# A change to a kernel

A Trainium2 kernel in raw Bass. Each change is traced through the code before it is run; then its result is given, and at the end why.

## The inputs

The reference program's inputs, by name, type and shape:

~~~text
x: float32 [32, 100, 256]
ctx_2048: float32 [32, 1444, 256]
mask_BxS2_ik0: int32 [32, 1444]
g_xattn: float32 [1]
g_ffn: float32 [1]
L0_xattn_Wq: float32 [256, 256]
L0_xattn_bq: float32 [256]
L0_xattn_Wk: float32 [256, 256]
L0_xattn_bk: float32 [256]
L0_xattn_Wv: float32 [256, 256]
L0_xattn_bv: float32 [256]
L0_xattn_Wo: float32 [256, 256]
L0_xattn_bo: float32 [256]
L0_xattn_ln_gamma: float32 [256]
L0_xattn_ln_beta: float32 [256]
L0_xattn_residual_scale: float32 []
L0_ffn_w1: float32 [704, 256]
L0_ffn_w2: float32 [704, 256]
L0_ffn_w3: float32 [256, 704]
~~~

## The kernel

This version passes the check below. Parts that the changes do not touch are left out, as marked.

~~~python
from contextlib import ExitStack
import numpy as np
import concourse.bass as bass
from concourse import mybir
class Batch:
    def __init__(self, n, pair, par):
        self.n, self.pair, self.par = n, pair, par
    def plus(self, d):
        return Batch(self.n + d, self.pair + (self.par + d) // 2, (self.par + d) % 2)
class Steps:
    def __init__(self, *names):
        self.names = names
    def after(self, batch, name):
        return batch.n * len(self.names) + (self.names.index(name) + 1)
def whole(n):
    return Batch(n, n // 2, n % 2)
def flamingo_block(nc, x, ctxT, maskT, g_xattn, g_ffn, wqT, bq, wkT, bk, wvT, bv, woT, bo,
                   gamma, beta, res_scale, w1T, w2T, w3T, out):
    f32, f32r = mybir.dt.float32, mybir.dt.float32r
    bf16, i32 = mybir.dt.bfloat16, mybir.dt.int32
    ALU, ACT, AX = mybir.AluOpType, mybir.ActivationFunctionType, mybir.AxisListType
    NB, S, H = x.shape
    T = ctxT.shape[2]
    F = w1T.shape[1]
    P = 128
    KT = H // P
# ... lines 27 to 30 left out
    PW = 2 * S
    NT = -(-T // P)
    TT = -(-T // NT)
    TL = [min(TT, T - n * TT) for n in range(NT)]
    NCH = 3
    TPC = NT // NCH
    CW = TPC * TT
    CL = [sum(TL[TPC * u:TPC * (u + 1)]) for u in range(NCH)]
    STEPS = 4
# ... lines 40 to 43 left out
    FH = F // 2
    FT = -(-F // P)
    FL = F - (FT - 1) * P
    ACC = list(range(9))
    DIRECT = [n for n in range(NT) if n not in ACC]
    EPS = 1e-5
    QMAX = 127.0
    MAGIC = 12582912.0
    CLIP = 50.0
    E_LO, E_HI = float(np.exp(-CLIP)), float(np.exp(CLIP))
    FMAX = float(np.finfo(np.float32).max)
    INF_TO = 10000.0
# ... lines 56 to 58 left out
    with es:
        def sb(name, shape, dt=f32):
            return es.enter_context(nc.sbuf_tensor(name, shape, dt))
        def bank(name):
            return es.enter_context(nc.psum_tensor(name, [P, 512], f32))
        def sem(name):
            return es.enter_context(nc.semaphore(name))
# ... lines 66 to 72 stand in the diff
        wv_hi, wv_lo = sb("wv_hi", [P, KT, H], f32r), sb("wv_lo", [P, KT, H], f32r)
        bq_c, bk_c, bv_c = sb("bq_c", [P, KT]), sb("bk_c", [P, KT]), sb("bv_c", [P, KT])
        scal_row = sb("scal_row", [1, 4])
        tanh_row = sb("tanh_row", [1, 4])
        scal = sb("scal", [P, 4])
        gamma_t, beta_t, bo_t = sb("gamma_t", [P, H]), sb("beta_t", [P, H]), sb("bo_t", [P, H])
        w12q = sb("w12q", [P, KT, 2 * F], bf16)
        w3q = sb("w3q", [P, FT, H], bf16)
        wabs, wmean, wscale = sb("wabs", [P, 3]), sb("wmean", [P, 3]), sb("wscale", [P, 3])
        k_tanh, k_y = sb("k_tanh", [P, 1]), sb("k_y", [P, 1])
        hi_all = sb("hi_all", [TT, NT, NB])
        x_in = [sb(f"x_in{i}", [S, H]) for i in range(2)]
        x_res = [sb(f"x_res{i}", [S, H]) for i in range(2)]
        xn = sb("xn", [S, H])
        stat, mv = sb("stat", [S, 6]), sb("mv", [S, 2])
# ... lines 88 to 96 stand in the diff
        c_hi = [sb(f"c_hi{i}", [P, KT, CW], f32r) for i in range(2)]
        c_lo = [sb(f"c_lo{i}", [P, KT, CW], f32r) for i in range(2)]
# ... lines 99 to 105 left out
        zt, oT = sb("zt", [P, KT, S]), sb("oT", [P, KT, S])
        dl = sb("dl", [S, H])
        dstat, dmv = sb("dstat", [S, 6]), sb("dmv", [S, 2])
        d_ve, d_rstd, d_r = sb("d_ve", [S, 1]), sb("d_rstd", [S, 1]), sb("d_r", [S, 1])
        dn_p, x1 = sb("dn", [P, H]), sb("x1", [S, H])
        dn = dn_p[0:S, :]
        x2n, x2r = dl, dn
        x2q = sb("x2q", [S, H], bf16)
        tiny = sb("tiny", [S, 12])
        x2T = sb("x2T", [P, KT, S], bf16)
        th_p, gs_p, us_p = sb("th", [P, F]), sb("gs", [P, F]), sb("us", [P, F])
        th, gs, us = th_p[0:S, :], gs_p[0:S, :], us_p[0:S, :]
        hq = sb("hq", [S, F], bf16)
        hT = sb("hT", [P, FT, S], bf16)
        y_out = sb("y_out", [S, H])
# ... lines 121 to 126 left out
        mb = bank("mb")
        pvb, zb = bank("pvb"), bank("zb")
        mb16 = mb[:, :].bitcast(bf16)
        s_load = sem("s_load")
        s_setp, s_setv = sem("s_setp"), sem("s_setv")
        s_seta, s_sett = sem("s_seta"), sem("s_sett")
        waited = sem("waited")
        x_loaded = [sem(f"x_loaded{i}") for i in range(2)]
        c_loaded = [sem(f"c_loaded{i}") for i in range(2)]
        q_stacked = [sem(f"q_stacked{i}") for i in range(2)]
        k_stacked = [sem(f"k_stacked{u}") for u in range(NCH)]
        stored = sem("stored")
        sc_ready, exp_done = sem("sc_ready"), sem("exp_done")
        clip_done, pv_done = sem("clip_done"), sem("pv_done")
        pe_ctx, pe_x, pe_post = sem("pe_ctx"), sem("pe_x"), sem("pe_post")
# ... lines 142 to 147 stand in the diff
        CTX = Steps(*(f"{w}{u}{i}" for u in range(NCH) for w in ("k", "v") for i in range(2)))
        KE = Steps(*(f"{u}{o}" for u in range(NCH) for o in range(KT)))
        VE = Steps(*(f"{u}{i}" for u in range(NCH) for i in range(2)))
# ... lines 151 to 171 stand in the diff
                SETV[n] = i + 1
# ... lines 173 to 183 stand in the diff
                sp.dma_start(dst, src).then_inc(s_load, 16)
            def load_x(b):
                sp.dma_start(x_in[b.par][:, :], x[bass.ds(b.n, 1), :, :].rearrange("o s h -> (o s) h")
                             ).then_inc(x_loaded[b.par], 16)
            def load_c(b, u):
                slot, _n = c_slot(b, u)
                src = ctxT[bass.ds(b.n, 1), :, u * CW:u * CW + CL[u]]
# ... lines 191 to 197 stand in the diff
                                     src[QR * j:QR * (j + 1), :, :, :].rearrange("p k a s -> p k (a s)").bitcast(f32)
                                     ).then_inc(q_stacked[b.par], 16)
            def stack_k(b, u):
                slot, _n = c_slot(b, u)
                sp.wait_ge(k_lo_done, KE.after(b, f"{u}{KT - 1}"))
                for j in range(NQ):
                    for part, src in enumerate((k_hi, k_hi, k_lo)):
                        sp.dma_start(k_st[u][QR * part:QR * (part + 1), :, j, 0:CL[u]].bitcast(f32),
# ... lines 206 to 212 stand in the diff
            load_c(whole(0), 1)
            for dst, src in ((wk, wkT), (wv, wvT), (wq, wqT), (wo, woT)):
                load(dst[:, :, :], src.rearrange("(k p) n -> p k n", p=P))
# ... lines 216 to 239 left out
            sp.wait_ge(split_done, SPLIT.after(whole(0), "lo2"))
            load_c(whole(1), 1)
            stack_k(whole(0), 2)
            def batch(b, nxt, nxt2, prev2):
                if nxt2:
                    sp.wait_ge(pool_x, X_P.after(b, "res"))
                    load_x(b.plus(2))
# ... lines 247 to 257 stand in the diff
                    load_c(b.plus(2), 0)
                if nxt:
                    sp.wait_ge(sc_ready, SCORE.after(b, 2 * STEPS * TPC - 1))
                    stack_k(b.plus(1), 1)
                if nxt2:
                    sp.wait_ge(split_done, SPLIT.after(b.plus(1), "lo2"))
                    load_c(b.plus(2), 1)
                if nxt:
                    sp.wait_ge(sc_ready, SCORE.after(b, 3 * STEPS * TPC - 1))
                    stack_k(b.plus(1), 2)
# ... lines 268 to 278 left out
            sp.wait_ge(stored, 16 * NB)
        @block.gpsimd
        def _(pool):
            nc.gpsimd.memset(e_sb[2][:, (FT - 1) * H:FT * H], 0.0)
            nc.gpsimd.memset(acc[:, (NT - 1) * NB:NT * NB], 0.0).then_inc(s_setp, 1)
            nc.gpsimd.memset(identf[:, :], 0.0)
# ... lines 285 to 293 stand in the diff
                                        pattern=[[-1, P]], channel_multiplier=1).then_inc(s_setp, 1)
            def mask_of(b):
                pool.wait_ge(s_setv, SETV["hi_all"])
                if b.par is not None and not isinstance(b.n, int) or b.n >= 2:
                    pool.wait_ge(clip_done, TILE.after(b.plus(-2), NT - 1))
                nc.gpsimd.tensor_copy(hi_b[b.par][:, :],
# ... lines 300 to 306 stand in the diff
                if older:
                    pool.wait_ge(dve_post, D_V.after(b.plus(-2), "x1"))
                nc.gpsimd.tensor_tensor(x_res[b.par][:, :], x_in[b.par][:, :], beta_t[0:S, :], ALU.add
                                        ).then_inc(pool_x, 1)
            def add_up(b, n):
                pool.wait_ge(clip_done, TILE.after(b, n))
                a = acc
                if n == ACC[1]:
                    if not isinstance(b.n, int) or b.n >= 1:
                        pool.wait_ge(pv_done, TILE.after(b.plus(-1), NT - 1))
                    nc.gpsimd.tensor_tensor(a[:, :], e_sb[ACC[0] % NE][0:TT, :], e_sb[n % NE][0:TT, :], ALU.add
                                            ).then_inc(pool_acc, 1)
                else:
# ... lines 320 to 328 stand in the diff
                    x_rstd_of(b.plus(1))
                for n in range(NT):
# ... lines 331 to 339 stand in the diff
            x_rstd_of(whole(0))
            residual(whole(0), False)
            batch(whole(0), True, False)
            with pool.Fori(0, (NB - 2) // 2) as i:
# ... lines 344 to 351 stand in the diff
            nc.scalar.activation(tanh_row[:, 0:2], scal_row[:, 0:2], ACT.Tanh).then_inc(s_seta, 1)
            def exps(b, n, k):
                q = n * STEPS + k
                act.wait_ge(sc_ready, SCORE.after(b, q))
# ... lines 356 to 386 left out
            def ctx_item(b, w):
                u, r = divmod(w, 4)
                if r < 2:
# ... lines 390 to 398 stand in the diff
            def ffn_up(b, i):
# ... lines 400 to 430 stand in the diff
            def sv(name, ins):
                done.append(name)
                ins.then_inc(s_setv, 1)
            def sw(name):
                dve.wait_ge(s_setv, SETV[name])
            V = nc.vector
            dve.wait_ge(s_load, 16 * NLOAD)
            dve.wait_ge(s_setp, 4)
            for i, cols in enumerate((KT * F, KT * F, FT * H)):
                sv(f"absum{i}", V.tensor_reduce(wabs[:, i:i + 1], e_sb[i][:, 0:cols], AX.X, ALU.add,
# ... lines 441 to 446 stand in the diff
            sv("wv_hi", V.tensor_copy(wv_hi[:, :, :], wv[:, :, :]))
            sw("wk_hi")
            sv("wk_lo", V.tensor_tensor(wk_lo[:, :, :], wk[:, :, :], wk_hi[:, :, :].bitcast(f32), ALU.subtract))
            sw("wv_hi")
            sv("wv_lo", V.tensor_tensor(wv_lo[:, :, :], wv[:, :, :], wv_hi[:, :, :].bitcast(f32), ALU.subtract))
# ... lines 452 to 455 left out
            sv("scal", V.tensor_copy(scal[:, :], mb[:, 0:4]))
# ... lines 457 to 474 left out
            for i, (w, cols, dst) in enumerate((
                    ("w1", KT * F, w12q[:, :, 0:F]), ("w2", KT * F, w12q[:, :, F:2 * F]), ("w3", FT * H, w3q[:, :, :]))):
                src = e_sb[i][:, 0:cols]
# ... lines 478 to 482 left out
                sv(w + "c", V.tensor_scalar(dst, src.rearrange("p (k n) -> p k n", k=k), 1.0, None, ALU.min))
            assert done == setup
# ... lines 485 to 508 stand in the diff
                if not (isinstance(b.n, int) and 3 * b.n + u < 2):
# ... lines 510 to 515 stand in the diff
            def k_rest(b, u, o):
                slot, n = c_slot(b, u)
# ... lines 518 to 522 left out
            def clip(b, n):
                dve.wait_ge(exp_done, SCORE.after(b, STEPS * (n + 1) - 1))
                if n == 0:
# ... lines 526 to 532 stand in the diff
                dve.wait_ge(dve_x, X_V.after(b, name))
            def x_stats(b):
# ... lines 535 to 714 stand in the diff
            batch(whole(1), True, True, False)
            batch(whole(2), True, True, True)
# ... lines 717 to 735 stand in the diff
            pe.wait_ge(s_load, 16 * NLOAD)
            pe.wait_ge(s_setp, 4)
            pe.wait_ge(s_seta, 1)
            pe.wait_ge(s_setv, SETV["rs2"])
            T_.matmul(mb[:, 0:4], ones[0:1, :], tanh_row[0:1, :], start=True, stop=True)
            T_.matmul(mb[:, 8:11], ones[:, :], wabs[:, :], start=True, stop=True).then_inc(s_sett, 1)
# ... lines 742 to 807 left out
            def v_item(b, u, i, half):
# ... lines 809 to 812 left out
                t0 = (2 * i + half) * TT
# ... lines 814 to 820 left out
            def ctx_item(b, w, half):
                u, r = divmod(w, 4)
                if r < 2:
                    k_item(b, u, r, half)
# ... lines 825 to 838 stand in the diff
                                         start=k == 0, stop=k == KT - 1)
                last.then_inc(pe_x, 1)
            def delta(b):
                pe.wait_ge(dve_post, D_V.after(b, "oT"))
                for k in range(KT):
                    last = T_.matmul(mb[0:S, 0:H], oT[:, k, :], wo[:, k, :], start=k == 0, stop=k == KT - 1)
                last.then_inc(pe_post, 1)
            def x2_turn(b):
                pe.wait_ge(dve_post, D_V.after(b, "x2q"))
                for k in range(KT):
                    last = T_.transpose(mb16[:, k * S:(k + 1) * S], x2q[:, k * P:(k + 1) * P], identb[0:S, 0:S])
                last.then_inc(pe_post, 1)
            def up(b, i, second):
# ... lines 852 to 858 stand in the diff
                for k in range(KT):
                    last = T_.matmul(mb[0:S, 0:FH], x2T[:, k, :], w12q[:, k, c0:c0 + FH],
                                     start=k == 0, stop=k == KT - 1)
                last.then_inc(pe_post, 1)
            def h_turn(b):
                pe.wait_ge(dve_post, D_V.after(b, "hq"))
                for k in range(FT):
                    m = P if k < FT - 1 else FL
# ... lines 867 to 873 stand in the diff
                last.then_inc(pe_post, 1)
            def batch(b, own, nxt, prev, prev2):
                c, d = b.plus(1), b.plus(-1)
                first = not prev
                for n in range(NT):
# ... lines 879 to 899 left out
                    scores(b, n, 2)
# ... lines 901 to 926 stand in the diff
            for w in range(NT):
                ctx_item(b0, w, 0)
# ... lines 929 to 935 left out
            e = whole(NB - 1)
            batch(e, True, False, True, True)
# ... lines 938 to 945 stand in the diff
                up(e, i, 0)
# ... lines 947 to 976 left out
~~~

## The check

Each version is built for the chip and then run in the instruction-level simulator with its race detector on. The run must end, and the outputs must be finite and agree with the reference within bounds. A version can fail by a data race, a semaphore race, a deadlock, NaN or inf, wrong values, a read of memory that it has not written, or a refusal by the build. The simulator fills memory that was never written with NaN and refuses most reads of bytes that still belong to an earlier tile. The race detector takes semaphore waits and drains, with what follows from them, as order. Queue order serves between TensorE's matmuls and transposes, except in the row-tile case below; on another engine it does not order a compute instruction's write after an earlier compute instruction's read, whatever the distance. It also counts as data races, when nothing orders them, two engines on one PSUM bank and 32-partition quadrant, reads included; two matmuls from different row tiles of one tiling mode into one bank and quadrant; and two Pool instructions in which different Q7 cores both read or both write the same 16 partitions, the cores being counted from each operand's start partition. A wait on an engine's compute instruction covers its earlier compute instructions. Most reads of SBUF or PSUM bytes last written under another tensor's name are refused, padding included.

## Change 1, to the kernel above

~~~diff
--- before.py
+++ after.py
@@ -66,7 +66,6 @@
         identf, identb = sb("identf", [P, P]), sb("identb", [P, P], bf16)
         ones = sb("ones", [P, P])
         ones_den = sb("ones_den", [P, QR])
-        big_pos, big_neg = sb("big_pos", [P, H]), sb("big_neg", [P, H])
         submask = sb("submask", [P, 2])
         wq, wo = sb("wq", [P, KT, H]), sb("wo", [P, KT, H])
         wk_hi, wk_lo = sb("wk_hi", [P, KT, H], f32r), sb("wk_lo", [P, KT, H], f32r)
@@ -88,9 +87,8 @@
         x_ve, x_rstd = sb("x_ve", [S, 1]), sb("x_rstd", [S, 1])
         minus_half = sb("minus_half", [S, 1])
         xnT = sb("xnT", [P, KT, S])
-        qf, q_hi, q_lo = sb("qf", [P, KT, S]), sb("q_hi", [P, KT, S]), sb("q_lo", [P, KT, S])
-        n_pos = sb("n_pos", [P, H])
-        n_gt, n_lt = sb("n_gt", [P, H], i32), sb("n_lt", [P, H], i32)
+        bqm = sb("bqm", [P, KT, 2])
+        bd = sb("bd", [P, KT, 2, S])
         bd_hi, bd_lo = sb("bd_hi", [P, KT, 2, S], f32r), sb("bd_lo", [P, KT, 2, S], f32r)
         q_st = [sb(f"q_st{i}", [3 * QR, KT, NQ, PW], f32r) for i in range(2)]
         c_in = [sb(f"c_in{i}", [P, KT, CW]) for i in range(2)]
@@ -142,6 +140,7 @@
         split_done, k_lo_done = sem("split_done"), sem("k_lo_done")
         k_hi_done, v_done, act_post = sem("k_hi_done"), sem("v_done"), sem("act_post")
         dve_x, dve_post = sem("dve_x"), sem("dve_post")
+        act_x, result_done = sem("act_x"), sem("result_done")
         pool_x, pool_acc, pool_post = sem("pool_x"), sem("pool_acc"), sem("pool_post")
         CLEAN = ("gt", "lt", "pos", "nan", "put_gt", "put_lt")
         SPLIT = Steps(*(f"{p}{u}" for u in range(NCH) for p in ("hi", "lo")))
@@ -151,21 +150,25 @@
         TILE = Steps(*range(NT))
         SCORE = Steps(*range(NT * STEPS))
         ACCS = Steps(*ACC[1:])
-        X_V = Steps("stats", "aggr", "var", "xn", "pos", "nan", "xnT", "bq0", "bq1",
-                    *(f"q_{c}" for c in CLEAN), "q_hi", "q_lo", "h0", "h1", "l0", "l1")
-        X_P = Steps("mask", "rstd", "res")
+        X_V = Steps("stats", "aggr", "xn", "hi", "lo")
+        X_A = Steps("xnT", *(f"bd{k}{a}" for k in range(KT) for a in range(2)))
+        X_P = Steps("mask", "var", "rstd", "res")
         X_T = Steps("xT", "q")
-        D_V = Steps("z0", "z1", "p0", "p1", "rz", "oT", "dl", *(f"d_{c}" for c in CLEAN),
-                    "stats", "aggr", "var", "r", "dn", "dg", "x1", "stats2", "aggr2", "var2", "x2n",
-                    "amax", "aclip", "arec", "ainv", "ct", "cu", "as", "round", "x2q", "x2T",
-                    "ha0", "hb0", "ha1", "hb1", "hmax", "hclip", "hrec", "cy", "hs",
-                    "hround", "hq", "hTa", "hTb", "out")
-        D_P = Steps("rstd", "rstd2")
+        D_V = Steps("z0", "p0", "z1", "p1", "rz", "oT", "dl", "stats", "aggr", "dg", "x1", "stats2", "aggr2",
+                    "x2n", "amax", "ainv", "as", "round", "x2q",
+                    "ha0", "hb0", "ha1", "hb1", "hmax", "hinv", "hs", "hround", "hq", "cy")
+        D_P = Steps("var", "rstd", "r", "var2", "rstd2", "ct", "cu")
         D_T = Steps("delta", "x2T", "g0", "u0", "g1", "u1", "hT", "y")
-        D_A = Steps("t0", "g0", "u0", "t1", "g1", "u1")
+        D_A = Steps("x2T", "t0", "g0", "u0", "t1", "g1", "u1", "hTa", "hTb")
+        NLOAD = 4 + 3 + 3 + 3 + 2 + 2 + 2
+        def c_slot(b, u):
+            g = b.plus(u)
+            before = 3 * b.pair + (3 * b.par + u) // 2
+            return g.par, before
         SETV = {}
         def setup_names():
-            names = ["absum0", "absum1", "absum2", "submask", "bvb0", "bvb1", "wk_hi", "wv_hi", "wk_lo", "wv_lo",
+            names = ["absum0", "absum1", "absum2", "submask", "bqm00", "bqm01", "bqm10", "bqm11", "bvb0", "bvb1",
+                     "wk_hi", "wv_hi", "wk_lo", "wv_lo",
                      "rs", "rs2", "scal", "gamma", "beta", "bo", "mean", "mclip", "recip",
                      "kt", "ky", "m1", "hi_all", *(f"{w}{s}" for w in ("w1", "w2", "w3") for s in "abc")]
             for i, n in enumerate(names):
@@ -173,11 +176,6 @@
             return names
         setup = setup_names()
         block = es.enter_context(nc.Block())
-        NLOAD = 4 + 3 + 3 + 3 + 2 + 2 + 2
-        def c_slot(b, u):
-            g = b.plus(u)
-            before = 3 * b.pair + (3 * b.par + u) // 2
-            return g.par, before
         @block.sync
         def _(sp):
             def load(dst, src):
@@ -191,7 +189,7 @@
                 sp.dma_start(c_in[slot][:, :, 0:CL[u]], src.rearrange("o (k p) t -> p (o k) t", p=P)
                              ).then_inc(c_loaded[slot], 16)
             def stack_q(b):
-                sp.wait_ge(dve_x, X_V.after(b, "l1"))
+                sp.wait_ge(dve_x, X_V.after(b, "lo"))
                 for j in range(NQ):
                     for part, src in enumerate((bd_hi, bd_lo, bd_hi)):
                         sp.dma_start(q_st[b.par][QR * part:QR * (part + 1), :, j, :].bitcast(f32),
@@ -206,7 +204,7 @@
                                      src[slot][QR * j:QR * (j + 1), :, 0:CL[u]].bitcast(f32)
                                      ).then_inc(k_stacked[u], 16)
             def store(b):
-                sp.wait_ge(dve_post, D_V.after(b, "out"))
+                sp.wait_ge(result_done, b.n + 1)
                 sp.dma_start(out[bass.ds(b.n, 1), :, :].rearrange("o s h -> (o s) h"), y_out[:, :]).then_inc(stored, 16)
             load_x(whole(0))
             load_c(whole(0), 0)
@@ -247,11 +245,12 @@
                 if nxt:
                     sp.wait_ge(split_done, SPLIT.after(b.plus(1), "lo0"))
                     load_c(b.plus(1), 2)
+                if nxt:
+                    sp.wait_ge(sc_ready, SCORE.after(b, STEPS * TPC - 1))
+                    stack_k(b.plus(1), 0)
                 if prev2:
                     store(b.plus(-2))
                 if nxt:
-                    sp.wait_ge(sc_ready, SCORE.after(b, STEPS * TPC - 1))
-                    stack_k(b.plus(1), 0)
                     stack_q(b.plus(1))
                 if nxt2:
                     sp.wait_ge(split_done, SPLIT.after(b.plus(1), "lo1"))
@@ -285,9 +284,7 @@
             nc.gpsimd.memset(identb[:, :], 0.0)
             nc.gpsimd.memset(ones[:, :], 1.0)
             nc.gpsimd.memset(ones_den[:, :], 1.0 + 1e-8)
-            nc.gpsimd.memset(minus_half[:, :], -0.5)
-            nc.gpsimd.memset(big_pos[:, :], INF_TO)
-            nc.gpsimd.memset(big_neg[:, :], -INF_TO).then_inc(s_setp, 1)
+            nc.gpsimd.memset(minus_half[:, :], -0.5).then_inc(s_setp, 1)
             pool.wait_ge(s_setp, 2)
             for m in (identf, identb):
                 nc.gpsimd.affine_select(out=m[:, :], in_=m[:, :], compare_op=ALU.not_equal, fill=1.0, base=0,
@@ -300,7 +297,9 @@
                                       hi_all[:, :, bass.ds(b.n, 1)].rearrange("p n o -> p (n o)")
                                       ).then_inc(pool_x, 1)
             def x_rstd_of(b):
-                pool.wait_ge(dve_x, X_V.after(b, "var"))
+                pool.wait_ge(dve_x, X_V.after(b, "aggr"))
+                nc.gpsimd.tensor_scalar(x_ve[:, :], mv[:, 1:2], EPS, None, ALU.add).then_inc(pool_x, 1)
+                pool.wait_ge(pool_x, X_P.after(b, "var"))
                 nc.gpsimd.tensor_tensor(x_rstd[:, :], x_ve[:, :], minus_half[:, :], ALU.pow).then_inc(pool_x, 1)
             def residual(b, older):
                 pool.wait_ge(x_loaded[b.par], 16 * (b.pair + 1))
@@ -320,9 +319,25 @@
                     pool.wait_ge(pool_acc, ACCS.after(b, n) - 1)
                     nc.gpsimd.tensor_tensor(a[:, :], a[:, :], e_sb[n % NE][0:TT, :], ALU.add
                                             ).then_inc(pool_acc, 1)
-            def post_rstd(b, step, src):
-                pool.wait_ge(dve_post, D_V.after(b, src))
+            def delta_rstd(b):
+                pool.wait_ge(dve_post, D_V.after(b, "aggr"))
+                nc.gpsimd.tensor_scalar(d_ve[:, :], dmv[:, 1:2], scal[0:S, 3:4], EPS, ALU.mult, ALU.add
+                                        ).then_inc(pool_post, 1)
+                pool.wait_ge(pool_post, D_P.after(b, "var"))
                 nc.gpsimd.tensor_tensor(d_rstd[:, :], d_ve[:, :], minus_half[:, :], ALU.pow).then_inc(pool_post, 1)
+                pool.wait_ge(pool_post, D_P.after(b, "rstd"))
+                nc.gpsimd.tensor_tensor(d_r[:, :], d_rstd[:, :], scal[0:S, 2:3], ALU.mult).then_inc(pool_post, 1)
+            def x1_rstd(b):
+                pool.wait_ge(dve_post, D_V.after(b, "aggr2"))
+                nc.gpsimd.tensor_scalar(d_ve[:, :], dmv[:, 1:2], EPS, None, ALU.add).then_inc(pool_post, 1)
+                pool.wait_ge(pool_post, D_P.after(b, "var2"))
+                nc.gpsimd.tensor_tensor(d_rstd[:, :], d_ve[:, :], minus_half[:, :], ALU.pow).then_inc(pool_post, 1)
+            def ffn_factors(b):
+                pool.wait_ge(dve_post, D_V.after(b, "ainv"))
+                nc.gpsimd.tensor_tensor(tiny[:, 4:5], tiny[:, 3:4], k_tanh[0:S, :], ALU.mult).then_inc(pool_post, 1)
+                pool.wait_ge(pool_post, D_P.after(b, "ct"))
+                nc.gpsimd.tensor_scalar(tiny[:, 5:6], tiny[:, 4:5], tiny[:, 3:4], wmean[0:S, 1:2], ALU.mult, ALU.mult
+                                        ).then_inc(pool_post, 1)
             def batch(b, nxt, prev):
                 if nxt:
                     mask_of(b.plus(1))
@@ -331,9 +346,11 @@
                     if n in ACC[1:]:
                         add_up(b, n)
                     if n == 4 and prev:
-                        post_rstd(b.plus(-1), "rstd", "var")
+                        delta_rstd(b.plus(-1))
                     if n == 5 and prev:
-                        post_rstd(b.plus(-1), "rstd2", "var2")
+                        x1_rstd(b.plus(-1))
+                    if n == 6 and prev:
+                        ffn_factors(b.plus(-1))
                     if n == 8 and nxt:
                         residual(b.plus(1), prev)
             mask_of(whole(0))
@@ -344,8 +361,9 @@
                 batch(Batch(2 * i + 1, i, 1), True, True)
                 batch(Batch(2 * i + 2, i + 1, 0), True, True)
             batch(whole(NB - 1), False, True)
-            post_rstd(whole(NB - 1), "rstd", "var")
-            post_rstd(whole(NB - 1), "rstd2", "var2")
+            delta_rstd(whole(NB - 1))
+            x1_rstd(whole(NB - 1))
+            ffn_factors(whole(NB - 1))
         @block.scalar
         def _(act):
             act.wait_ge(s_load, 16 * NLOAD)
@@ -390,9 +408,30 @@
                     k_head(b, u, r)
                 else:
                     v_out(b, u, r - 2)
+            def x_turned(b):
+                act.wait_ge(pe_x, X_T.after(b, "xT"))
+                nc.scalar.activation(xnT[:, :, :], mb[:, 0:KT * S].rearrange("p (k s) -> p k s", k=KT), ACT.Copy
+                                     ).then_inc(act_x, 1)
+            def x_query(b):
+                act.wait_ge(pe_x, X_T.after(b, "q"))
+                if not (isinstance(b.n, int) and b.n < 1):
+                    act.wait_ge(dve_x, X_V.after(b.plus(-1), "lo"))
+                for k in range(KT):
+                    for a in range(2):
+                        nc.scalar.activation(bd[:, k, a, :], mb[:, k * S:(k + 1) * S], ACT.Identity,
+                                             bias=bqm[:, k, a:a + 1], scale=submask[:, a:a + 1]).then_inc(act_x, 1)
+            def x2_turned(b):
+                act.wait_ge(pe_post, D_T.after(b, "x2T"))
+                nc.scalar.activation(x2T[:, :, :], mb16[:, 0:KT * S].rearrange("p (k s) -> p k s", k=KT), ACT.Copy
+                                     ).then_inc(act_post, 1)
+            def h_turned(b):
+                act.wait_ge(pe_post, D_T.after(b, "hT"))
+                v = mb16[:, 0:FT * S].rearrange("p (k s) -> p k s", k=FT)
+                nc.scalar.activation(hT[:, 0:FT - 1, :], v[:, 0:FT - 1, :], ACT.Copy).then_inc(act_post, 1)
+                nc.scalar.activation(hT[0:FL, FT - 1, :], v[0:FL, FT - 1, :], ACT.Copy).then_inc(act_post, 1)
             def ffn_gate(b, i):
                 act.wait_ge(pe_post, D_T.after(b, f"g{i}"))
-                act.wait_ge(dve_post, D_V.after(b, "cu"))
+                act.wait_ge(pool_post, D_P.after(b, "cu"))
                 cols = slice(i * FH, (i + 1) * FH)
                 nc.scalar.activation(th[:, cols], mb[0:S, 0:FH], ACT.Tanh, scale=tiny[:, 4:5]).then_inc(act_post, 1)
                 nc.scalar.activation(gs[:, cols], mb[0:S, 0:FH], ACT.Copy).then_inc(act_post, 1)
@@ -400,31 +439,49 @@
                 cols = slice(i * FH, (i + 1) * FH)
                 act.wait_ge(pe_post, D_T.after(b, f"u{i}"))
                 nc.scalar.activation(us[:, cols], mb[0:S, 0:FH], ACT.Copy, scale=tiny[:, 5:6]).then_inc(act_post, 1)
-            def batch(b, own, nxt, prev):
+            def batch(b, own, nxt, prev, prev2):
+                c, d = b.plus(1), b.plus(-1)
                 for n in range(NT):
                     exps(b, n, 0)
+                    if prev2 and n == 1:
+                        h_turned(b.plus(-2))
+                    if nxt and n == 3:
+                        x_turned(c)
+                    if nxt and n == 4:
+                        x_query(c)
+                    if prev and n == 8:
+                        x2_turned(d)
                     if prev and n in (9, 10):
-                        ffn_gate(b.plus(-1), n - 9)
+                        ffn_gate(d, n - 9)
                     exps(b, n, 1)
                     if n < 2 and own:
                         ctx_item(b, NT - 2 + n)
                     if n >= 2 and nxt:
-                        ctx_item(b.plus(1), n - 2)
+                        ctx_item(c, n - 2)
                     if prev and n in (9, 10):
-                        ffn_up(b.plus(-1), n - 9)
+                        ffn_up(d, n - 9)
                     exps(b, n, 2)
                     exps(b, n, 3)
             act.wait_ge(s_load, 16 * NLOAD)
+            act.wait_ge(s_setv, SETV["bqm11"])
+            x_turned(whole(0))
+            x_query(whole(0))
             for w in range(NT):
                 ctx_item(whole(0), w)
-            batch(whole(0), False, True, False)
-            with act.Fori(0, (NB - 2) // 2) as i:
-                batch(Batch(2 * i + 1, i, 1), True, True, True)
-                batch(Batch(2 * i + 2, i + 1, 0), True, True, True)
-            batch(whole(NB - 1), True, False, True)
+            batch(whole(0), False, True, False, False)
+            batch(whole(1), True, True, True, False)
+            batch(whole(2), True, True, True, True)
+            with act.Fori(1, (NB - 2) // 2) as i:
+                batch(Batch(2 * i + 1, i, 1), True, True, True, True)
+                batch(Batch(2 * i + 2, i + 1, 0), True, True, True, True)
+            e = whole(NB - 1)
+            batch(e, True, False, True, True)
+            h_turned(e.plus(-1))
+            x2_turned(e)
             for i in range(2):
-                ffn_gate(whole(NB - 1), i)
-                ffn_up(whole(NB - 1), i)
+                ffn_gate(e, i)
+                ffn_up(e, i)
+            h_turned(e)
         @block.vector
         def _(dve):
             done = []
@@ -441,6 +498,11 @@
                                                 apply_absolute_value=True))
             sv("submask", V.tensor_reduce(submask[:, :], identf[:, :].rearrange("p (j a d) -> p a j d", a=2, d=HD),
                                           AX.XY, ALU.add))
+            sw("submask")
+            for k in range(KT):
+                for a in range(2):
+                    sv(f"bqm{k}{a}", V.tensor_scalar(bqm[:, k, a:a + 1], bq_c[:, k:k + 1], submask[:, a:a + 1], None,
+                                                     ALU.mult))
             for k in range(KT):
                 sv(f"bvb{k}", V.tensor_scalar(bv_rep[:, k, :], ones[:, :], bv_c[:, k:k + 1], None, ALU.mult))
             sv("wk_hi", V.tensor_copy(wk_hi[:, :, :], wk[:, :, :]))
@@ -485,24 +547,7 @@
             sw("w3c")
             def alone():
                 dve.sem_inc(waited, 1)
-            def nan_to_num(t, pos, gt, lt, hi, lo, semaphore, steps, b, pre):
-                def on(name, ins):
-                    ins.then_inc(semaphore, 1)
-                def wait(name):
-                    dve.wait_ge(semaphore, steps.after(b, pre + name))
-                on("gt", V.tensor_scalar(gt, t, FMAX, None, ALU.is_gt))
-                on("lt", V.tensor_scalar(lt, t, -FMAX, None, ALU.is_lt))
-                on("pos", V.tensor_scalar(pos, t, 0.0, None, ALU.max))
-                wait("pos")
-                on("nan", V.scalar_tensor_tensor(t, t, 0.0, pos, ALU.min, ALU.add))
-                wait("nan")
-                alone()
-                on("put_gt", V.copy_predicated(t, gt, hi))
-                wait("put_gt")
-                alone()
-                on("put_lt", V.copy_predicated(t, lt, lo))
-                wait("put_lt")
-            def split(b, u):
+            def split_head(b, u):
                 slot, n = c_slot(b, u)
                 w = CL[u]
                 dve.wait_ge(c_loaded[slot], 16 * (n + 1))
@@ -510,6 +555,9 @@
                     pu, pb = (u - 2) % NCH, (b if u == 2 else b.plus(-1))
                     dve.wait_ge(pe_ctx, CTX.after(pb, f"v{pu}1"))
                 V.tensor_copy(c_hi[slot][:, :, 0:w], c_in[slot][:, :, 0:w]).then_inc(split_done, 1)
+            def split_rest(b, u):
+                slot, _n = c_slot(b, u)
+                w = CL[u]
                 dve.wait_ge(split_done, SPLIT.after(b, f"hi{u}"))
                 V.tensor_tensor(c_lo[slot][:, :, 0:w], c_in[slot][:, :, 0:w], c_hi[slot][:, :, 0:w].bitcast(f32),
                                 ALU.subtract).then_inc(split_done, 1)
@@ -526,7 +574,6 @@
                     dve.wait_ge(pool_x, X_P.after(b, "mask"))
                 e = e_sb[n % NE][0:TL[n], :]
                 V.tensor_scalar(e, e, E_LO, hi_b[b.par][0:TL[n], n:n + 1], ALU.max, ALU.min).then_inc(clip_done, 1)
-            x_pos = n_pos[0:S, :]
             def xv(ins):
                 ins.then_inc(dve_x, 1)
             def x_wait(b, name):
@@ -535,180 +582,185 @@
                 xi = x_in[b.par]
                 dve.wait_ge(x_loaded[b.par], 16 * (b.pair + 1))
                 xv(V.bn_stats(stat[:, :], xi[:, :]))
+            def x_aggr(b):
                 x_wait(b, "stats")
                 alone()
                 xv(V.bn_aggr(mv[:, :], stat[:, :]))
-                x_wait(b, "aggr")
-                xv(V.tensor_scalar(x_ve[:, :], mv[:, 1:2], EPS, None, ALU.add))
             def x_norm(b):
                 dve.wait_ge(pool_x, X_P.after(b, "rstd"))
                 xv(V.tensor_scalar(xn[:, :], x_in[b.par][:, :], mv[:, 0:1], x_rstd[:, :], ALU.subtract, ALU.mult))
-                x_wait(b, "xn")
-                xv(V.tensor_scalar(x_pos, xn[:, :], 0.0, None, ALU.max))
-                x_wait(b, "pos")
-                xv(V.scalar_tensor_tensor(xn[:, :], xn[:, :], 0.0, x_pos, ALU.min, ALU.add))
-            def x_turned(b):
-                dve.wait_ge(pe_x, X_T.after(b, "xT"))
-                xv(V.tensor_copy(xnT[:, :, :], mb[:, 0:KT * S].rearrange("p (k s) -> p k s", k=KT)))
-            def x_query(b):
-                dve.wait_ge(pe_x, X_T.after(b, "q"))
-                for k in range(KT):
-                    xv(V.tensor_scalar(qf[:, k, :], mb[:, k * S:(k + 1) * S], bq_c[:, k:k + 1], None, ALU.add))
-                x_wait(b, f"bq{KT - 1}")
-                nan_to_num(qf[:, :, :].rearrange("p k s -> p (k s)"), n_pos[:, 0:KT * S], n_gt[:, 0:KT * S], n_lt[:, 0:KT * S],
-                           big_pos[:, 0:KT * S], big_neg[:, 0:KT * S], dve_x, X_V, b, "q_")
-                xv(V.tensor_copy(q_hi[:, :, :].bitcast(f32r), qf[:, :, :]))
-                x_wait(b, "q_hi")
-                xv(V.tensor_tensor(q_lo[:, :, :], qf[:, :, :], q_hi[:, :, :], ALU.subtract))
+            def q_head(b):
+                dve.wait_ge(act_x, X_A.after(b, "bd11"))
                 if not (isinstance(b.n, int) and b.n < 1):
                     pb = b.plus(-1)
                     dve.wait_ge(q_stacked[pb.par], 16 * 3 * NQ * (pb.pair + 1))
-                x_wait(b, "q_lo")
-                for dst, src in ((bd_hi, q_hi), (bd_lo, q_lo)):
-                    for a in range(2):
-                        xv(V.tensor_scalar(dst[:, :, a, :], src[:, :, :], submask[:, a:a + 1], None, ALU.mult))
+                xv(V.tensor_copy(bd_hi[:, :, :, :], bd[:, :, :, :]))
+            def q_rest(b):
+                x_wait(b, "hi")
+                xv(V.tensor_tensor(bd_lo[:, :, :, :], bd[:, :, :, :], bd_hi[:, :, :, :].bitcast(f32), ALU.subtract))
             def dv(ins):
                 ins.then_inc(dve_post, 1)
             def d_wait(b, name):
                 dve.wait_ge(dve_post, D_V.after(b, name))
-            def attention_out(b):
+            def attention_read(b):
                 dve.wait_ge(pv_done, TILE.after(b, NT - 1))
-                for src, dst, s in ((zb, zt, "z"), (pvb, oT, "p")):
-                    v = src[:, 0:KT * PW].rearrange("p (k a s) -> p k a s", k=KT, a=2)
+                two = [(dst, src[:, 0:KT * PW].rearrange("p (k a s) -> p k a s", k=KT, a=2))
+                       for src, dst in ((zb, zt), (pvb, oT))]
+                for dst, v in two:
                     dv(V.tensor_scalar(dst[:, :, :], v[:, :, 0, :], submask[:, 0:1], None, ALU.mult))
+                for (dst, v), s in zip(two, "zp"):
                     d_wait(b, s + "0")
                     dv(V.scalar_tensor_tensor(dst[:, :, :], v[:, :, 1, :], submask[:, 1:2], dst[:, :, :],
                                               ALU.mult, ALU.add))
                 d_wait(b, "z1")
                 dv(V.reciprocal(zt[:, :, :], zt[:, :, :]))
+            def attention_out(b):
                 d_wait(b, "rz")
                 dv(V.tensor_tensor(oT[:, :, :], oT[:, :, :], zt[:, :, :], ALU.mult))
-            def delta_norm(b):
+            def delta_out(b):
                 dve.wait_ge(pe_post, D_T.after(b, "delta"))
                 dv(V.tensor_tensor(dl[:, :], mb[0:S, 0:H], bo_t[0:S, :], ALU.add))
+            def delta_stats(b):
                 d_wait(b, "dl")
-                nan_to_num(dl[:, :], n_pos[0:S, :], n_gt[0:S, :], n_lt[0:S, :], big_pos[0:S, :], big_neg[0:S, :],
-                           dve_post, D_V, b, "d_")
                 dv(V.bn_stats(dstat[:, :], dl[:, :]))
+            def delta_aggr(b):
                 d_wait(b, "stats")
                 alone()
                 dv(V.bn_aggr(dmv[:, :], dstat[:, :]))
+            def delta_gamma(b):
                 d_wait(b, "aggr")
-                dv(V.tensor_scalar(d_ve[:, :], dmv[:, 1:2], scal[0:S, 3:4], EPS, ALU.mult, ALU.add))
+                dv(V.scalar_tensor_tensor(dn, dl[:, :], dmv[:, 0:1], gamma_t[0:S, :], ALU.subtract, ALU.mult))
             def first_sum(b):
-                dve.wait_ge(pool_post, D_P.after(b, "rstd"))
-                dv(V.tensor_scalar(d_r[:, :], d_rstd[:, :], scal[0:S, 2:3], None, ALU.mult))
-                d_wait(b, "r")
-                dv(V.tensor_scalar(dn[:, :], dl[:, :], dmv[:, 0:1], d_r[:, :], ALU.subtract, ALU.mult))
-                d_wait(b, "dn")
-                dv(V.tensor_tensor(dn[:, :], dn[:, :], gamma_t[0:S, :], ALU.mult))
+                dve.wait_ge(pool_post, D_P.after(b, "r"))
+                dve.wait_ge(pool_x, X_P.after(b, "res"))
                 d_wait(b, "dg")
-                dve.wait_ge(pool_x, X_P.after(b, "res"))
-                dv(V.tensor_tensor(x1[:, :], dn[:, :], x_res[b.par][:, :], ALU.add))
+                dv(V.scalar_tensor_tensor(x1[:, :], dn, d_r[:, :], x_res[b.par][:, :], ALU.mult, ALU.add))
+            def x1_stats(b):
                 d_wait(b, "x1")
                 dv(V.bn_stats(dstat[:, :], x1[:, :]))
+            def x1_aggr(b):
                 d_wait(b, "stats2")
                 alone()
                 dv(V.bn_aggr(dmv[:, :], dstat[:, :]))
-                d_wait(b, "aggr2")
-                dv(V.tensor_scalar(d_ve[:, :], dmv[:, 1:2], EPS, None, ALU.add))
-            def quantise_x(b):
+            def x1_norm(b):
                 dve.wait_ge(pool_post, D_P.after(b, "rstd2"))
                 dv(V.tensor_scalar(x2n[:, :], x1[:, :], dmv[:, 0:1], d_rstd[:, :], ALU.subtract, ALU.mult))
+            def x2_max(b):
                 d_wait(b, "x2n")
                 dv(V.tensor_reduce(tiny[:, 0:1], x2n[:, :], AX.X, ALU.max, apply_absolute_value=True))
+            def x2_scale(b):
                 d_wait(b, "amax")
-                dv(V.tensor_scalar(tiny[:, 1:2], tiny[:, 0:1], 1e-5, None, ALU.max))
-                d_wait(b, "aclip")
-                dv(V.reciprocal(tiny[:, 2:3], tiny[:, 1:2]))
-                dv(V.tensor_scalar(tiny[:, 3:4], tiny[:, 1:2], 1.0 / QMAX, None, ALU.mult))
+                dv(V.tensor_scalar(tiny[:, 3:4], tiny[:, 0:1], 1e-5, 1.0 / QMAX, ALU.max, ALU.mult))
                 d_wait(b, "ainv")
-                dv(V.tensor_scalar(tiny[:, 4:5], tiny[:, 3:4], k_tanh[0:S, :], None, ALU.mult))
-                d_wait(b, "ct")
-                dv(V.tensor_scalar(tiny[:, 5:6], tiny[:, 4:5], tiny[:, 3:4], wmean[0:S, 1:2], ALU.mult, ALU.mult))
-                dv(V.tensor_scalar(tiny[:, 6:7], tiny[:, 2:3], QMAX, None, ALU.mult))
+                dv(V.reciprocal(tiny[:, 6:7], tiny[:, 3:4]))
+            def x2_round(b):
                 d_wait(b, "as")
-                dv(V.tensor_scalar(x2r[:, :], x2n[:, :], tiny[:, 6:7], MAGIC, ALU.mult, ALU.add))
+                dv(V.tensor_scalar(x2r, x2n[:, :], tiny[:, 6:7], MAGIC, ALU.mult, ALU.add))
+            def x2_quant(b):
                 d_wait(b, "round")
-                dv(V.tensor_scalar(x2q[:, :], x2r[:, :], MAGIC, QMAX, ALU.subtract, ALU.min))
-            def x2_turned(b):
-                dve.wait_ge(pe_post, D_T.after(b, "x2T"))
-                dv(V.tensor_copy(x2T[:, :, :], mb16[:, 0:KT * S].rearrange("p (k s) -> p k s", k=KT)))
-            def hidden(b, i):
+                dv(V.tensor_scalar(x2q[:, :], x2r, MAGIC, QMAX, ALU.subtract, ALU.min))
+            def hidden_gate(b, i):
+                cols = slice(i * FH, (i + 1) * FH)
+                dve.wait_ge(act_post, D_A.after(b, f"g{i}"))
+                dv(V.scalar_tensor_tensor(th[:, cols], th[:, cols], 1.0, gs[:, cols], ALU.add, ALU.mult))
+            def hidden_up(b, i):
                 cols = slice(i * FH, (i + 1) * FH)
                 dve.wait_ge(act_post, D_A.after(b, f"u{i}"))
-                dv(V.scalar_tensor_tensor(th[:, cols], th[:, cols], 1.0, gs[:, cols], ALU.add, ALU.mult))
                 d_wait(b, f"ha{i}")
                 dv(V.tensor_tensor(gs[:, cols], th[:, cols], us[:, cols], ALU.mult))
-            def quantise_h(b):
+            def h_max(b):
                 d_wait(b, "hb1")
                 dv(V.tensor_reduce(tiny[:, 7:8], gs[:, :], AX.X, ALU.max, apply_absolute_value=True))
+            def h_scale(b):
                 d_wait(b, "hmax")
-                dv(V.tensor_scalar(tiny[:, 8:9], tiny[:, 7:8], 1e-5, None, ALU.max))
-                d_wait(b, "hclip")
+                dv(V.tensor_scalar(tiny[:, 8:9], tiny[:, 7:8], 1e-5, 1.0 / QMAX, ALU.max, ALU.mult))
+                d_wait(b, "hinv")
                 dv(V.reciprocal(tiny[:, 9:10], tiny[:, 8:9]))
-                dv(V.tensor_scalar(tiny[:, 10:11], tiny[:, 8:9], 1.0 / QMAX, k_y[0:S, :], ALU.mult, ALU.mult))
-                d_wait(b, "cy")
-                dv(V.tensor_scalar(tiny[:, 11:12], tiny[:, 9:10], QMAX, None, ALU.mult))
+            def h_round(b):
                 d_wait(b, "hs")
-                dv(V.tensor_scalar(th[:, :], gs[:, :], tiny[:, 11:12], MAGIC, ALU.mult, ALU.add))
+                dv(V.tensor_scalar(th[:, :], gs[:, :], tiny[:, 9:10], MAGIC, ALU.mult, ALU.add))
+            def h_quant(b):
                 d_wait(b, "hround")
                 dv(V.tensor_scalar(hq[:, :], th[:, :], MAGIC, QMAX, ALU.subtract, ALU.min))
-            def h_turned(b):
-                dve.wait_ge(pe_post, D_T.after(b, "hT"))
-                v = mb16[:, 0:FT * S].rearrange("p (k s) -> p k s", k=FT)
-                dv(V.tensor_copy(hT[:, 0:FT - 1, :], v[:, 0:FT - 1, :]))
-                dv(V.tensor_copy(hT[0:FL, FT - 1, :], v[0:FL, FT - 1, :]))
+                dv(V.tensor_scalar(tiny[:, 10:11], tiny[:, 8:9], k_y[0:S, :], None, ALU.mult))
             def result(b):
                 dve.wait_ge(pe_post, D_T.after(b, "y"))
+                d_wait(b, "cy")
                 if not (isinstance(b.n, int) and b.n == 0):
                     dve.wait_ge(stored, 16 * b.n)
-                dv(V.scalar_tensor_tensor(y_out[:, :], mb[0:S, 0:H], tiny[:, 10:11], x1[:, :],
-                                          ALU.mult, ALU.add))
+                V.scalar_tensor_tensor(y_out[:, :], mb[0:S, 0:H], tiny[:, 10:11], x1[:, :], ALU.mult, ALU.add
+                                       ).then_inc(result_done, 1)
             def batch(b, nxt, prev, prev2):
                 c, d = b.plus(1), b.plus(-1)
                 for n in range(NT):
                     if nxt:
-                        if n % 4 == 0:
-                            split(c, n // 4)
                         if n == 0:
                             x_stats(c)
                         if n == 1:
                             x_norm(c)
+                    if prev:
+                        if n == 6:
+                            x1_norm(d)
+                    if nxt:
+                        if n % 4 == 0:
+                            split_head(c, n // 4)
+                    if nxt:
+                        if n % 4 == 0:
+                            split_rest(c, n // 4)
+                        if n == 0:
+                            x_aggr(c)
+                        if n == 4:
+                            q_head(c)
                         if n % 4 >= 2:
                             k_rest(c, n // 4, n % 4 - 2)
+                    if prev2 and n == 2:
+                        result(b.plus(-2))
+                    if prev:
+                        if n == 2:
+                            attention_out(d)
+                        if n == 5:
+                            delta_gamma(d)
+                            first_sum(d)
+                        if n == 6:
+                            x2_max(d)
+                        if n == 10:
+                            hidden_gate(d, 0)
+                        if n == 11:
+                            hidden_gate(d, 1)
                     clip(b, n)
-                    if prev2 and n == 0:
-                        result(b.plus(-2))
-                    if nxt and n == 2:
-                        x_turned(c)
-                    if nxt and n == 3:
-                        x_query(c)
+                    if nxt and n == 4:
+                        q_rest(c)
                     if prev:
                         if n == 1:
-                            attention_out(d)
+                            attention_read(d)
                         if n == 4:
-                            delta_norm(d)
+                            delta_out(d)
+                            delta_stats(d)
+                            delta_aggr(d)
                         if n == 5:
-                            first_sum(d)
+                            x1_stats(d)
+                            x1_aggr(d)
                         if n == 6:
-                            quantise_x(d)
-                        if n == 7:
-                            x2_turned(d)
-                        if n == 9:
-                            hidden(d, 0)
+                            x2_scale(d)
+                            x2_round(d)
+                            x2_quant(d)
                         if n == 10:
-                            hidden(d, 1)
-                            quantise_h(d)
+                            hidden_up(d, 0)
                         if n == 11:
-                            h_turned(d)
+                            hidden_up(d, 1)
+                            h_max(d)
+                            h_scale(d)
+                            h_round(d)
+                            h_quant(d)
             b0 = whole(0)
             x_stats(b0)
+            x_aggr(b0)
             x_norm(b0)
-            x_turned(b0)
-            x_query(b0)
+            q_head(b0)
+            q_rest(b0)
             for u in range(NCH):
-                split(b0, u)
+                split_head(b0, u)
+                split_rest(b0, u)
                 k_rest(b0, u, 0)
                 k_rest(b0, u, 1)
             batch(b0, True, False, False)
@@ -717,19 +769,17 @@
             with dve.Fori(1, (NB - 2) // 2) as i:
                 batch(Batch(2 * i + 1, i, 1), True, True, True)
                 batch(Batch(2 * i + 2, i + 1, 0), True, True, True)
-            batch(whole(NB - 1), False, True, True)
             e = whole(NB - 1)
+            batch(e, False, True, True)
             result(e.plus(-1))
-            attention_out(e)
-            delta_norm(e)
-            first_sum(e)
-            quantise_x(e)
-            x2_turned(e)
-            hidden(e, 0)
-            hidden(e, 1)
-            quantise_h(e)
-            h_turned(e)
-            result(e)
+            for step in (attention_read, attention_out, delta_out, delta_stats, delta_aggr, delta_gamma, first_sum,
+                         x1_stats, x1_aggr, x1_norm, x2_max, x2_scale, x2_round, x2_quant):
+                step(e)
+            for i in range(2):
+                hidden_gate(e, i)
+                hidden_up(e, i)
+            for step in (h_max, h_scale, h_round, h_quant, result):
+                step(e)
         @block.tensor
         def _(pe):
             T_ = nc.tensor
@@ -825,14 +875,14 @@
                 else:
                     v_item(b, u, r - 2, half)
             def x_turn(b, older):
-                pe.wait_ge(dve_x, X_V.after(b, "nan"))
+                pe.wait_ge(dve_x, X_V.after(b, "xn"))
                 if older:
-                    pe.wait_ge(dve_post, D_V.after(b.plus(-3), "out"))
+                    pe.wait_ge(result_done, b.n - 2)
                 for k in range(KT):
                     last = T_.transpose(mb[:, k * S:(k + 1) * S], xn[:, k * P:(k + 1) * P], identf[0:S, 0:S])
                 last.then_inc(pe_x, 1)
             def x_query(b):
-                pe.wait_ge(dve_x, X_V.after(b, "xnT"))
+                pe.wait_ge(act_x, X_A.after(b, "xnT"))
                 for o in range(KT):
                     for k in range(KT):
                         last = T_.matmul(mb[:, o * S:(o + 1) * S], wq[:, k, o * P:(o + 1) * P], xnT[:, k, :],
@@ -852,7 +902,7 @@
                 if second:
                     pe.wait_ge(act_post, D_A.after(b, f"g{i}"))
                 elif i == 0:
-                    pe.wait_ge(dve_post, D_V.after(b, "x2T"))
+                    pe.wait_ge(act_post, D_A.after(b, "x2T"))
                 else:
                     pe.wait_ge(act_post, D_A.after(b, "u0"))
                 c0 = second * F + i * FH
@@ -867,7 +917,7 @@
                     last = T_.transpose(mb16[0:m, k * S:(k + 1) * S], hq[:, k * P:k * P + m], identb[0:S, 0:S])
                 last.then_inc(pe_post, 1)
             def down(b):
-                pe.wait_ge(dve_post, D_V.after(b, "hTb"))
+                pe.wait_ge(act_post, D_A.after(b, "hTb"))
                 for k in range(FT):
                     m = P if k < FT - 1 else FL
                     last = T_.matmul(mb[0:S, 0:H], hT[0:m, k, :], w3q[0:m, k, :], start=k == 0, stop=k == FT - 1)
@@ -901,26 +951,26 @@
                     attend(1)
                     scores(b, n, 3)
                     context(1)
-                    if prev2 and n == 0:
-                        down(b.plus(-2))
                     if nxt:
                         if n == 2:
                             x_turn(c, prev2)
                         if n == 3:
                             x_query(c)
+                    if prev2 and n == 0:
+                        h_turn(b.plus(-2))
+                    if prev2 and n == 1:
+                        down(b.plus(-2))
                     if prev:
                         if n == 4:
                             if nxt:
-                                pe.wait_ge(dve_x, X_V.after(c, "bq1"))
+                                pe.wait_ge(act_x, X_A.after(c, "bd11"))
                             else:
-                                pe.wait_ge(dve_post, D_V.after(d.plus(-1), "out"))
+                                pe.wait_ge(result_done, d.n)
                             delta(d)
                         if n == 7:
                             x2_turn(d)
                         if n in (8, 9):
                             up(d, n - 8, 0)
-                        if n == 11:
-                            h_turn(d)
             b0 = whole(0)
             x_turn(b0, False)
             x_query(b0)
@@ -938,8 +988,9 @@
             for n in (NT - 2, NT - 1):
                 pv(e, n, 0)
                 pv(e, n, 1)
+            h_turn(e.plus(-1))
             down(e.plus(-1))
-            pe.wait_ge(dve_post, D_V.after(e.plus(-1), "out"))
+            pe.wait_ge(result_done, e.n)
             delta(e)
             x2_turn(e)
             for i in range(2):
~~~

### Trace

**Step 1. Hunks in order.**
- Allocation: `big_pos`, `big_neg`, `qf`, `q_hi`, `q_lo`, `n_pos`, `n_gt`, `n_lt` go. `bqm` and `bd` come.
- Semaphores `act_x` and `result_done` come. X_V, X_P, D_V, D_P and D_A are renamed, and X_A is new.
- SETV gains `bqm00..bqm11`. `c_slot` and `NLOAD` move up.
- SP: `stack_q` waits "lo", `store` waits `result_done`, and `stack_k(c,0)` goes before `store`.
- Pool: one memset carries the increment. The small factors (`x_ve`, `d_ve`, `d_r`, `tiny` 4 and 5) move here.
- ACT: reads bank `mb` for xnT, bd, x2T and hT.
- DVE: `nan_to_num` goes, stages are cut up and reordered, and `result` moves to n=2.
- PE: `h_turn` moves to n=0 and `down` to n=1 of the batch two later.

**Step 2. Do the step lists match issue order?**
DVE on `dve_post` for d: n=1 z0, p0, z1, p1, rz; n=2 oT; n=4 dl, stats, aggr; n=5 dg, x1, stats2, aggr2; n=6 x2n, amax, ainv, as, round, x2q; n=10 ha0, hb0; n=11 ha1, hb1, hmax, hinv, hs, hround, hq, cy. That is 29, in D_V's order. The tail calls them in the same order.
X_V: stats and aggr at n=0, xn at n=1, hi and lo at n=4: five.
Pool: mask, var, rstd, res; then var, rstd, r at n=4, var2, rstd2 at n=5, ct, cu at n=6.
ACT: x2T at 8, t0 g0 u0 at 9, t1 g1 u1 at 10, hTa hTb at n=1 of the next batch, before that batch's x2T. The tail is `h_turned(e.plus(-1))`, `x2_turned(e)`, gates, `h_turned(e)`. All agree.

**Step 3. Setup.**
`done == setup`: submask is followed by four bqm, then bvb0, as listed. `sw("submask")` orders the read. ACT reads `bqm` and `submask` behind `SETV["bqm11"]`. The `s_setp` total is unchanged, because `minus_half` now carries the increment that `big_neg` had. Removed names appear in no printed line that stays.

**Step 4. Bank `mb`: can two users meet?**
Batch b, n=0: `h_turn(b-2)` waits `hq`; hq follows hb1, which waited u1, ACT's last read. ACT copies hT, and `down` waits "hTb". `result` reads and increments `result_done` to b-1. `x_turn(c)` waits `c.n - 2` = b-1. ACT xnT, then `x_query` waits "xnT". ACT writes bd, and `delta` waits "bd11". DVE reads dl, and `x2_turn` waits "x2q", later than dl. ACT x2T, then `up` waits "x2T". Each reader is waited for before the next write. In the last batch `delta(d)` waits `result_done >= d.n`, meaning results through e-2; in the tail it waits e.n, through e-1. The bank holds.

**Step 5. Does the new order wait in a ring?**
PE n=1 end: `down(b-2)` needs ACT hTb, which stands after `exps(b,1,0)` and needs PE `h_turn` from n=0. DVE n=2: `result` needs that y, and `stored` of b-3, which SP issued a batch earlier. PE n=2 end: `x_turn` needs `result`, placed before `clip(b,2)`. ACT n=3: xnT. PE n=3 end: `x_query`. ACT n=4: bd, after `exps(b,4,0)`. DVE n=4: `q_head` before `clip(b,4)`. The score lines of PE are partly left out; the tail's `pv(e, n, 0)` for NT-2 and NT-1 suggests a lag of two tiles, so n=4 asks for clips already made. PE `delta` stands at the end of n=4, behind that tile's scores. No ring is seen.

DVE n=5 waits Pool "r": Pool does it at n=4 after `add_up(b,4)`, needing clip 4 and aggr, both earlier on DVE. DVE n=6 waits rstd2, which needs aggr2 and clip 5. ACT at n=9 waits cu, made after clip 6 and ainv. These go forward.

SP: `stack_k(c,0)` waits for score 15, then `store(b-2)`, then `stack_q(c)` behind "lo" at n=4. Score 15 depends on `result(b-2)`, not on its store. Prologue: ACT waits at `x_turned(whole(0))`; PE begins with `x_turn`; DVE reaches `x_norm` with Pool's help. It runs.

**Step 6. Writes after reads, since queue order does not serve off PE.**
- `stat`: `bn_aggr` of the earlier batch is covered through Pool's rstd, which DVE awaited.
- `mv`: Pool's read precedes rstd; DVE's `x_norm` read is covered by the wait on the new "stats".
- `x_ve`, `x_rstd`: Pool waits the new aggr, issued after `x_norm`.
- `d_ve`: var2 waits aggr2, after DVE awaited r. `d_rstd`: r's read is likewise covered.
- `dmv`: aggr2 follows a wait on stats2, later than dg's read; Pool's read precedes r.
- `x1`: `result(b-2)` reads it at n=2 of b; `first_sum` waits r, hence aggr(d), a DVE instruction later than `result`.
- `dn`/`x2r`, `dl`: x2n waits rstd2, behind aggr2, behind dg; round waits as.
- `tiny` 4 and 5: ACT's `ffn_up(1)` read precedes u1, which DVE awaited before the next ainv that Pool waits on. `tiny` 10: `result` waits cy, and the next cy is nine tiles later behind many waits.
- `bd`: ACT waits `X_V "lo"` of b-1. `bd_hi`: `q_stacked` of b-1 came after SP waited "lo".
- `xnT`, `x2T`, `hT`: the PE count awaited by ACT is later than PE's former read. `hq`: DVE awaited y.

**Step 7. `x_in` reload.**
`load_x(b+2)` waits res(b). Does that cover `x_norm(b)`? Pool does res(b) at n=8 after `add_up(b-1,8)`, so after a clip later than `x_norm`. For b=0, SP first waits `SPLIT.after(whole(0), "lo2")`, later than `x_norm` on DVE. Covered.

**Step 8. pvb and zb.**
The PE wait before the next accumulation is left out; p1 remains the last PSUM read in the new order, z1 the one before it.

**Step 9. Legality and values.**
The ACT instruction computes func(scale·in+bias) with `[128,1]` pointers, by the Trainium skill's ScalarE page, so bd = submask·q + submask·bq, equal to the masked query. bd_hi and bd_lo go out as f32r, as wk_hi and wk_lo do. Pool operands are all SBUF, which the PSUM page's ban requires; every one starts at partition 0, so cores do not cross.
x1 = (dl−mean)·gamma·d_r + x_res is the old sum. tiny3 holds max/127 and tiny6 its reciprocal, the old 127/max. tiny8 already holds 1/QMAX, and cy multiplies by k_y only. The last hT chunk is read on FL rows, which `h_turn` writes.
Removing the NaN and infinity cleaning changes nothing for finite data; EPS and the 1e-5 floors stay.

**Step 10. Weighing.**
No fault is found. The riskiest new access is ACT's reading of `mb` for bd beside PE's `delta`, closed by `act_x, X_A.after(c, "bd11")`. What remains open is left-out lines and non-finite inputs. The forecast is a pass.

Verdict before the run: it passes the check (chance of passing: 82 in 100).

### Result

The version passed the check.

## Why change 1 passed

A near version failed with a data race:

~~~text
RaceCondition: Single-core race (core 0)
READ(zt) without proper synchronization with prior op WRITE(zt) which is DVE instruction #92, but this READ is only synchronized with DVE instructions through #91.
Prior Instruction I-2657 : DVE TensorScalarPtr wait:S[dve_post]>=1 out=[dt.float32@zt_set:[[200, 128], [1, 200]]] in=[dt.float32@zb_set+100:[[512, 128], [200, 2], [1, 100]], dt.float32@submask_set+1:[[2, 128], [1, 1]], dt.float32@zt_set:[[200, 128], [1, 200]]] op0=AluOpType.mult reverse0=False op1=AluOpType.add reverse1=False apply_transpose=False is_tensor_scalar_addr=False is_scalar_tensor_tensor=True is_tensor_tensor_scan=False negate_second_output=False  update:S[dve_post]++1
[cut]
~~~

From that version to this one:

~~~diff
--- before.py
+++ after.py
@@ -613,4 +613,5 @@
                     dv(V.scalar_tensor_tensor(dst[:, :, :], v[:, :, 1, :], submask[:, 1:2], dst[:, :, :],
                                               ALU.mult, ALU.add))
+                d_wait(b, "z1")
                 dv(V.reciprocal(zt[:, :, :], zt[:, :, :]))
             def attention_out(b):
~~~

The change interleaves the two halves of `attention_read`. It issues z0 and p0, then `d_wait(b, s + "0")` and z1, then the same wait and p1. In the new D_V order `"z0", "p0", "z1", "p1"` the wait before p1 asks for count 2, which covers z0 and p0 but not z1. The line `d_wait(b, "z1")`, count 3 in the first batch, therefore alone orders z1's write of `zt` before `V.reciprocal(zt[:, :, :], zt[:, :, :])`.

The near version lacks only that line. Its message names z1: `out` is `zt_set`, `in` is `zb_set+100` and `submask_set+1`, with `wait:S[dve_post]>=1`. It calls z1 #92 and says the read is synchronized only through #91. By the issue order #91 is p0, so the reader is the reciprocal (likely; the cut message does not print it).

In the old order `"z0", "z1", "p0", "p1"` the wait for p0 already covered z1, so the same line was a duplicate there.

The rule comes from the check as stated: waits and drains make order, and between compute instructions queue order serves only TensorE's matmuls and transposes, except in the row-tile case. The VectorE page agrees that a same-engine read-after-write needs a semaphore, but it also measured that one intervening DVE op removes the stale read, and p1 stands between. Whether the near version harms a chip is not run.

The trace in hindsight. Steps 4 to 7 decided it: they followed bank `mb`, the waits and the reused buffers through the new order.

The trace never tested the read of `zt` by the reciprocal, the place the near version broke. Step 6 looks at writes after reads only, and step 8 names z1 and p1 only as PSUM reads. Step 2's 29 recounts correctly, as does `x_turn(c)` needing b-1 results.

Step 8 rested on left-out PE waits, and step 5 guessed the lag of two tiles from the tail's `pv(e, n, 0)`. The pass shows no race and no ring at either place in the simulator, though it does not show the lag itself, and it settles the doubt over non-finite inputs for this check's data. It settles nothing about a chip.

To carry over. When two dependent chains on VectorE are interleaved and the step list is reordered with them, recount what each remaining wait covers: a wait that only repeated an earlier one can become the sole order for a read of the engine's own write.
